# A change to a kernel

A Trainium2 kernel in raw Bass. Each change is traced through the code before it is run; then its result is given, and at the end why.

## The reference

~~~python
import numpy as np
import jax
import jax.numpy as jnp
def _softmax(x, axis=-1):
    return jax.nn.softmax(x, axis=axis)
def _gelu(x):
    return jax.nn.gelu(x, approximate=True)
def _silu(x):
    return jax.nn.silu(x)
def _sigmoid(x):
    return jax.nn.sigmoid(x)
def _layernorm(x, axis=-1, eps=1e-05):
    m = jnp.mean(x, axis=axis, keepdims=True)
    v = jnp.var(x, axis=axis, keepdims=True)
    return (x - m) / jnp.sqrt(v + eps)
def _scatter_add(tgt, idx, src, axis=0):
    return tgt.at[idx].add(src)
def _segment_sum(src, seg, n):
    return jax.ops.segment_sum(src, seg, n)
kernel_name = 'mk_adaln_d1_jaxref_r4_e3b618'
def setup_inputs(seed: int=0):
    np.random.seed(seed)
    _w = jnp.asarray
    def _L0_attn_setup():
        import jax, jax.numpy as jnp
        import numpy as np
        import math
        HIDDEN = 256
        key = jax.random.key(seed)
        kx, kq, kk, kv = jax.random.split(key, 4)
        B, S, H = (4, 1024, HIDDEN)
        scale = 1.0 / math.sqrt(H)
        x = jax.random.normal(kx, (B, S, H), dtype=jnp.float32)
        Wq = jax.random.normal(kq, (H, H), dtype=jnp.float32) * scale
        Wk = jax.random.normal(kk, (H, H), dtype=jnp.float32) * scale
        Wv = jax.random.normal(kv, (H, H), dtype=jnp.float32) * scale
        return {'x': x, 'Wq': Wq, 'Wk': Wk, 'Wv': Wv}
    _L0_attn_in = _L0_attn_setup()
    def _L0_ffn_setup():
        import jax, jax.numpy as jnp
        import numpy as np
        from jax import lax
        D = 256
        E = 8
        F = 1024
        TOP_K = 2
        key = jax.random.key(seed)
        ks = jax.random.split(key, 8)
        s = 0.02
        return {'x': jax.random.normal(ks[0], (4, 512, D), dtype=jnp.float32), 'gate_w': jax.random.normal(ks[1], (D, E), dtype=jnp.float32) * s, 'gate_b': jnp.zeros((E,), dtype=jnp.float32), 'w1': jax.random.normal(ks[2], (E, D, F), dtype=jnp.float32) * s, 'b1': jnp.zeros((E, F), dtype=jnp.float32), 'w2': jax.random.normal(ks[3], (E, F, D), dtype=jnp.float32) * s, 'b2': jnp.zeros((E, D), dtype=jnp.float32)}
    _L0_ffn_in = _L0_ffn_setup()
    _L0_c = _w((lambda *s: np.random.randn(*s).astype(np.float32) * 0.05)(8, 256))
    _L0_wmod = _w((lambda *s: np.random.randn(*s).astype(np.float32) * 0.05)(256, 6 * 256) * 256 ** (-0.5))
    _d = {'L0_attn_x': _L0_attn_in['x'], 'L0_attn_Wq': _L0_attn_in['Wq'], 'L0_attn_Wk': _L0_attn_in['Wk'], 'L0_attn_Wv': _L0_attn_in['Wv'], 'L0_ffn_gate_w': _L0_ffn_in['gate_w'], 'L0_ffn_gate_b': _L0_ffn_in['gate_b'], 'L0_ffn_w1': _L0_ffn_in['w1'], 'L0_ffn_b1': _L0_ffn_in['b1'], 'L0_ffn_w2': _L0_ffn_in['w2'], 'L0_ffn_b2': _L0_ffn_in['b2'], 'L0_c': _L0_c, 'L0_wmod': _L0_wmod}
    _x0 = _d['L0_attn_x']
    _d['L0_attn_x'] = jax.random.normal(jax.random.fold_in(jax.random.key(seed), 1), (8, 512, 256), dtype=_x0.dtype)
    del _x0
    return _d
def reference(L0_attn_x, L0_attn_Wq, L0_attn_Wk, L0_attn_Wv, L0_ffn_gate_w, L0_ffn_gate_b, L0_ffn_w1, L0_ffn_b1, L0_ffn_w2, L0_ffn_b2, L0_c, L0_wmod):
    def _L0_attn_ref(x, Wq, Wk, Wv):
        import jax, jax.numpy as jnp
        import numpy as np
        import math
        HIDDEN = 256
        B, S, H = x.shape
        q = jnp.einsum('bsh,oh->bso', x, Wq)
        k = jnp.einsum('bsh,oh->bso', x, Wk)
        v = jnp.einsum('bsh,oh->bso', x, Wv)
        scores = jnp.einsum('bqh,bkh->bqk', q, k) / jnp.sqrt(jnp.float32(H))
        causal = jnp.tril(jnp.ones((S, S), dtype=bool))
        scores = jnp.where(causal[None, :, :], scores, -jnp.inf)
        att = jax.nn.softmax(scores, axis=-1)
        return jnp.einsum('bqk,bkh->bqh', att, v)
    def _L0_ffn_ref(x, gate_w, gate_b, w1, b1, w2, b2):
        import jax, jax.numpy as jnp
        import numpy as np
        from jax import lax
        D = 256
        E = 8
        F = 1024
        TOP_K = 2
        B, S, _ = x.shape
        flat = x.reshape(-1, D)
        T = flat.shape[0]
        logits = flat @ gate_w + gate_b
        topv, topi = lax.top_k(logits, TOP_K)
        topw = jax.nn.softmax(topv.astype(jnp.float32), axis=-1).astype(x.dtype)
        routing = jnp.zeros_like(logits).at[jnp.arange(T)[:, None], topi].set(topw)
        def body(acc, params):
            W1e, b1e, W2e, b2e, we = params
            h = jax.nn.gelu(flat @ W1e + b1e, approximate=False)
            out = h @ W2e + b2e
            return (acc + out * we[:, None], None)
        init = jnp.zeros_like(flat)
        final, _ = lax.scan(body, init, (w1, b1, w2, b2, routing.T))
        return final.reshape(B, S, D)
    x = L0_attn_x
    mod = (_silu(L0_c) @ L0_wmod).reshape(L0_c.shape[0], 6, 1, -1)
    sa, ca, ga, sb, cb, gb = (mod[:, 0], mod[:, 1], mod[:, 2], mod[:, 3], mod[:, 4], mod[:, 5])
    ga = (2 * (ga >= 0) - 1) * jnp.maximum(jnp.abs(ga), 0.25)
    gb = (2 * (gb >= 0) - 1) * jnp.maximum(jnp.abs(gb), 0.25)
    h = _layernorm(x, axis=-1) * (1 + ca) + sa
    x = x + ga * _L0_attn_ref(h, L0_attn_Wq, L0_attn_Wk, L0_attn_Wv)
    h = _layernorm(x, axis=-1) * (1 + cb) + sb
    x = x + gb * _L0_ffn_ref(h, L0_ffn_gate_w, L0_ffn_gate_b, L0_ffn_w1, L0_ffn_b1, L0_ffn_w2, L0_ffn_b2)
    return x
_drawn_inputs = setup_inputs
def setup_inputs(seed=0):
    import zlib
    import numpy as np
    out = dict(_drawn_inputs(seed))
    spreads = {'L0_ffn_gate_b': (0.0, 0.49), 'L0_ffn_b1': (0.0, 0.8), 'L0_ffn_b2': (0.0, 0.45)}
    factors = {'L0_ffn_w1': 2.913, 'L0_ffn_w2': 2.717}
    for name, (base, spread) in spreads.items():
        noise = np.random.default_rng([zlib.crc32(name.encode()), seed]).standard_normal(out[name].shape)
        drawn = base * np.exp(spread * noise) if base else spread * noise
        out[name] = jnp.asarray(drawn.astype(out[name].dtype))
    for name, factor in factors.items():
        out[name] = (out[name] * factor).astype(out[name].dtype)
    return out
~~~

## The kernel

This version passes the check below. Parts that the changes do not touch are left out, as marked.

~~~python
from contextlib import ExitStack
import concourse.bass as bass
from concourse import mybir
from concourse.alu_op_type import AluOpType as ALU
F32 = mybir.dt.float32
F32R = mybir.dt.float32r
BF16 = mybir.dt.bfloat16
I32 = mybir.dt.int32
U32 = mybir.dt.uint32
ACT = mybir.ActivationFunctionType
AX = mybir.AxisListType
P = 128
B, S, D = 8, 512, 256
NB = S // P
KD = D // P
E, F = 8, 1024
KF = F // P
NT = B * S
TT = 256
TB = TT // P
CAP = NT + TT
TILES = 2 * NT // TT + E
GB, RW, ID, ROW = D, 2 * D, 2 * D + E, 2 * D + 2 * E
# ... lines 24 to 28 left out
class Batch:
    def __init__(self, val, half, pair):
        self.val, self.half, self.pair = val, half, pair
    def next(self):
        return Batch(self.val + 1, 1 - self.half, self.pair + self.half)
    def prev(self):
        return Batch(self.val - 1, 1 - self.half, self.pair - (1 - self.half))
def wait(eng, sem, count):
    if isinstance(count, int) and count <= 0:
        return
    eng.wait_ge(sem, count + 1)
def start(eng, *sems):
    for sem in sems:
        eng.sem_inc(sem, 1)
class Chain:
    def __init__(self, eng, sem, per, times):
        self.eng, self.sem, self.per, self.base, self.n = eng, sem, per, times * per, 0
    def so_far(self):
        return self.sem, self.base + self.n
    def step(self, ins):
        self.n += 1
        assert self.n <= self.per
        ins.then_inc(self.sem, 1)
    def done(self):
        wait(self.eng, *self.so_far())
# ... lines 54 to 63 left out
def there(b, more=0):
    return b is not None and not (isinstance(b.val, int) and b.val + more >= B)
# ... lines 66 to 71 left out
def layer(nc, x, Wq, Wk, Wv, gate_w, gate_b, w1, b1, w2, b2, c, wmod, out):
    ctx = ExitStack()
    with ctx:
# ... lines 75 to 78 left out
        lists = nc.dram_tensor("lists", [E * CAP, ROW], F32).ap()
# ... lines 80 to 99 left out
        def s1(name, shape, dt=F32):
            return sb(name, shape, dt, one)
# ... lines 102 to 118 left out
        gbias = s1("gbias", [P, NB, E])
# ... lines 120 to 128 left out
        xa = [s1(f"xa{n}", [P, NB, D]) for n in range(2)]
        xr = [s1(f"xr{n}", [P, NB, D]) for n in range(2)]
        mb = [s1(f"mb{n}", [P, 3, D]) for n in range(2)]
        mt = [s1(f"mt{n}", [P, 4]) for n in range(2)]
        xn = [s1(f"xn{n}", [P, NB, D]) for n in range(2)]
        st1 = s1("st1", [P, NB, 6])
        mv1 = s1("mv1", [P, NB, 2])
        ln1 = s1("ln1", [P, 4, NB])
        r1 = s1("r1", [P, NB])
        mean1 = s1("mean1", [P, NB])
        st2 = s1("st2", [P, NB, 6])
        mv2 = s1("mv2", [P, NB, 2])
        ln2 = s1("ln2", [P, 4, NB])
        r2 = s1("r2", [P, NB])
        hf = s1("hf", [P, KD, S])
        hh = [s1("hh0", [P, KD, S], F32R), batch1[0]]
# ... lines 145 to 156 left out
        rows = s1("rows", [P, 2 * NB, ROW])
        rows_i = rows[:, :, :].bitcast(I32)
# ... lines 159 to 166 left out
        before = s1("before", [P, NB + 1, E], BF16)
        dl = s1("dl", [P, NB])
        el = s1("el", [P, NB])
        wt = s1("wt", [P, 3, NB])
        ra = s1("ra", [P, NB, E])
# ... lines 172 to 177 stand in the diff
        cnti = s1("cnti", [1, 2, E], I32)
        unit = s1("unit", [1, E])
# ... lines 180 to 183 left out
        aux_i = aux[:, :, :].bitcast(I32)
# ... lines 185 to 192 left out
        ps = ctx.enter_context(nc.psum_tensor("ps", [P, 8, 512], F32))
        BANK_T, BANK_QA, BANK_QB, BANK_S, BANK_P, BANK_O = 0, 2, 3, 4, 6, 7
        BANK_H, BANK_Y, BANK_X, BANK_YT = 0, 4, 6, 7
        w_in = sem("w_in")
        consts = sem("consts")
        iotas = sem("iotas")
        setup_pe = sem("setup_pe")
        setup_act = sem("setup_act")
        setup_dve = sem("setup_dve")
        mod_out = sem("mod_out")
        xa_in = [sem(f"xa_in{n}") for n in range(2)]
        xr_in = [sem(f"xr_in{n}") for n in range(2)]
        mb_in = [sem(f"mb_in{n}") for n in range(2)]
        gb_in = [sem(f"gb_in{n}") for n in range(2)]
        x1_out = [sem(f"x1_out{n}") for n in range(2)]
        scattered = [sem(f"scattered{n}") for n in range(2)]
        rows_free = sem("rows_free")
        mt_ready = sem("mt_ready")
        l1a, l1b, l2a, l2b = sem("l1a"), sem("l1b"), sem("l2a"), sem("l2b")
        l1_act, l2_act = sem("l1_act"), sem("l2_act")
        xn_ready = sem("xn_ready")
        t_done = sem("t_done")
        h_full = sem("h_full")
        h_hi, h_lo = sem("h_hi"), sem("h_lo")
        q_done, q_hi, q_lo = sem("q_done"), sem("q_hi"), sem("q_lo")
        v_done, v_hi, v_lo = sem("v_done"), sem("v_hi"), sem("v_lo")
        s_done, neg_max, p_exp = sem("s_done"), sem("neg_max"), sem("p_exp")
        pt_done, pt_hi, pt_lo = sem("pt_done"), sem("pt_hi"), sem("pt_lo")
        o_done, r_inv, o_scaled = sem("o_done"), sem("r_inv"), sem("o_scaled")
        x1_ready = sem("x1_ready")
        h2_mid, h2_ready = sem("h2_mid"), sem("h2_ready")
        gt_done, g_full = sem("gt_done"), sem("g_full")
        lg_done, lg_read = sem("lg_done"), sem("lg_read")
        ra_s, rb_s, rc_s = sem("ra_s"), sem("rb_s"), sem("rc_s")
        el_done = sem("el_done")
        ps_done, ps_read = sem("ps_done"), sem("ps_read")
        cnt_done, tab_s = sem("cnt_done"), sem("tab_s")
# ... lines 230 to 233 left out
        w_hi, w_lo = sem("w_hi"), sem("w_lo")
# ... lines 235 to 237 left out
        x_hi, x_lo = sem("x_hi"), sem("x_lo")
        m1_done, g_act, g_hi, g_lo = sem("m1_done"), sem("g_act"), sem("g_hi"), sem("g_lo")
        m2_done, y_act, yt_done, y_sc = sem("m2_done"), sem("y_act"), sem("yt_done"), sem("y_sc")
        added = sem("added")
# ... lines 242 to 248 stand in the diff
            eng.wait_ge(over, 4)
        def tile_range(eng, e):
            def load(col, low, high):
                at = tab[0:1, col:col + 1] if isinstance(col, int) else tab[0:1, bass.ds(col, 1)]
                return eng.value_load(at, min_val=low, max_val=high)
            return load(e + 0, 0, TILES - 1), load(e + 1, 1, TILES), load(e + 9, 0, E * CAP)
        def wait_alone(eng, *waits):
            for sm, n in waits:
                (eng.wait_ge if any(sm is d for d in dma_sems) else lambda *w: wait(eng, *w))(sm, n)
            eng.sem_inc(passed, 1)
        @block.sync
        def _(sp):
            for dst, src in (
# ... lines 262 to 266 left out
                (gw[:, :, :], gate_w.rearrange("(j p) e -> p j e", p=P)),
                (rows80[0:E * KF, :], b1.rearrange("e (j p) -> (e j) p", p=P)),
# ... lines 269 to 275 stand in the diff
            def load_xa(b):
                sp.dma_start(xa[b.half][:, :, :], at(xb, b.val).rearrange("a p i d -> p (a i) d")) \
                  .then_inc(xa_in[b.half], 16)
            def load_stage(e):
                sp.dma_start(stage1[:, :, :], at(w1, e).rearrange("a (j p) f -> p (a j) f", p=P)).then_inc(st_in, 16)
                sp.dma_start(stage2[:, :, :], at(w2, e).rearrange("a (j p) d -> p (a j) d", p=P)).then_inc(st_in, 16)
            first = Batch(0, 0, 0)
            load_xa(first)
            load_xa(first.next())
            wait(sp, setup_dve, SETUP_MODS)
            sp.dma_start(modd, mods[:, :, :].rearrange("b m d -> b (m d)")).then_inc(mod_out, 16)
            load_stage(0)
            sp.wait_ge(mod_out, 16)
            def load_batch(b):
                sp.dma_start(xr[b.half][:, :, :], at(xb, b.val).rearrange("a p i d -> p (a i) d")) \
                  .then_inc(xr_in[b.half], 16)
                sp.dma_start(mb[b.half][:, :, :].rearrange("p m d -> p (m d)"),
                             at(modd, b.val)[:, 2 * D:5 * D].rearrange("a d -> (a d)").partition_broadcast(P)).then_inc(mb_in[b.half], 16)
            def load_gb(b):
                sp.dma_start(rows[:, b.half * NB:(b.half + 1) * NB, GB:GB + D],
                             at(modd, b.val)[:, 5 * D:6 * D].rearrange("a d -> (a d)").partition_broadcast(P)
                             .unsqueeze(1).to_broadcast([P, NB, D])).then_inc(gb_in[b.half], 16)
# ... lines 298 to 309 stand in the diff
                        sp.wait_ge(x1_out[g.half], 16 * (g.pair + 1))
                    load_batch(a)
                if b is not None:
# ... lines 313 to 327 stand in the diff
                  .then_inc(pad_out, 16)
            sp.wait_ge(pad_out, 16 * E)
            def load_xt(row):
                sp.dma_start(xt[:, :, :], lists[bass.ds(row, TT), 0:D].rearrange("(s p) d -> p s d", p=P)) \
                  .then_inc(xt_in, 16)
            def expert(e, half, later):
                lo, hi, base = tile_range(sp, e)
                with sp.Fori(lo, hi) as g:
                    row = nc.s_assert_within(sp.snap(g * TT + base), 0, E * CAP - TT,
                                             skip_runtime_bounds_check_because="a list's tiles lie within it")
                    wait(sp, x_done, g)
                    load_xt(row)
                if later == 2:
                    wait(sp, w_lo, 2 * e + 4)
                    load_stage(e + 2)
            over_experts(sp, expert)
            total = sp.value_load(tab[0:1, E:E + 1], min_val=E, max_val=TILES)
            wait(sp, x_done, total)
# ... lines 346 to 354 stand in the diff
            pool.memset(trib[:, :], 0.0).then_inc(consts, 1)
            pool.memset(onesb[:, :], 1.0).then_inc(consts, 1)
            pool.wait_ge(consts, 5)
            pool.affine_select(out=ident[:, :], in_=ident[:, :], compare_op=ALU.not_equal, fill=1.0,
                               base=0, pattern=[[-1, P]], channel_multiplier=1).then_inc(consts, 1)
            pool.affine_select(out=identb[:, :], in_=identb[:, :], compare_op=ALU.not_equal, fill=1.0,
                               base=0, pattern=[[-1, P]], channel_multiplier=1).then_inc(consts, 1)
            pool.affine_select(out=maskb[:, :], in_=maskb[:, :], compare_op=ALU.is_ge, fill=MASKED,
                               base=0, pattern=[[-1, P]], channel_multiplier=1).then_inc(consts, 1)
            pool.affine_select(out=trib[:, :], in_=trib[:, :], compare_op=ALU.is_ge, fill=1.0,
                               base=0, pattern=[[-1, P]], channel_multiplier=1).then_inc(consts, 1)
            pool.iota(iota8[:, :, :], [[0, NB], [1, E]], base=0, channel_multiplier=0,
                      allow_small_or_imprecise_dtypes=True).then_inc(iotas, 1)
            pool.iota(ecap[:, :, :], [[0, NB], [1, E]], base=0, channel_multiplier=0,
# ... lines 369 to 376 stand in the diff
                wait(pool, w_hi, 2 * (e + 1))
                pool.tensor_tensor(w1l[half][:, :, :], stage1[:, :, :], w1h[half][:, :, :].bitcast(F32),
# ... lines 379 to 392 stand in the diff
            def residual(b, i):
                wait(pool, o_scaled, NB * b.val + i + 1)
                if i == 0:
# ... lines 396 to 431 stand in the diff
            pool.wait_ge(pad_out, 16 * E)
            for half in range(2):
                pool.wait_ge(x1_out[half], 16 * (B // 2))
            def add_rows(g):
                wait_alone(pool, (y_sc, 2 * g + 2))
                for s in range(TB):
                    pool.indirect_dma_start(
# ... lines 439 to 442 left out
                pool.sem_inc(y_free, 1)
            def expert(e, half, later):
                lo, hi, base = tile_range(pool, e)
# ... lines 446 to 448 left out
                with pool.Fori(lo, hi) as g:
# ... lines 450 to 452 left out
                    pool.dma_start(aux[:, :, :], lists[bass.ds(row, TT), D:ROW]
                                   .rearrange("(s p) d -> p s d", p=P)).then_inc(aux_in, 16)
            over_experts(pool, expert)
            total = pool.value_load(tab[0:1, E:E + 1], min_val=E, max_val=TILES)
# ... lines 457 to 463 stand in the diff
            def seed(b, sem_in, per, buf, sem_out):
                wait(act, sem_in, per * (b.val + 1))
# ... lines 466 to 478 stand in the diff
                wait(act, pt_done, NB * b.val + i - 1)
                act.activation(pr[i % 2][:, 0:(i + 1) * P], ps[:, BANK_S + i % 2, 0:(i + 1) * P], ACT.Exp,
                               bias=nmax[:, i:i + 1], accum_out=rsum[:, i:i + 1]).then_inc(p_exp, 1)
            def probs_hi(b, i):
                wait(act, pt_done, NB * b.val + i + 1)
                wait(act, o_done, NB * b.val + i - 1)
                act.activation(pth[i % 2][:, 0:i + 1, :],
                               ps[:, BANK_P, 0:(i + 1) * P].rearrange("p (j q) -> p j q", q=P),
                               ACT.Copy).then_inc(pt_hi, 1)
            def queries_hi(b, m):
                wait(act, q_done, KD * b.val + m + 1)
                wait(act, s_done, NB * (b.val - 1))
                act.activation(qh[b.half][:, m, :], ps[:, BANK_QA + m, :], ACT.Copy).then_inc(q_hi, 1)
            def values_hi(b, p):
                wait(act, v_done, 2 * b.val + p + 1)
                wait(act, o_done, NB * (b.val - 1))
                act.activation(vh[b.half][:, 2 * p:2 * p + 2, :],
                               ps[:, BANK_QA + p, :].rearrange("p (i d) -> p i d", i=2), ACT.Copy).then_inc(v_hi, 1)
            def h2T(b):
                wait(act, gt_done, b.val + 1)
                wait(act, lg_done, b.val)
                for j in range(KD):
                    act.activation(h2f[:, j, :], ps[:, BANK_T + j, :], ACT.Copy).then_inc(g_full, 1)
            def exp_gap(b):
                wait(act, ra_s, RA * (b.val + 1))
                wait(act, rb_s, RB * b.val)
                act.activation(el[:, :], dl[:, :], ACT.Exp).then_inc(el_done, 1)
# ... lines 506 to 543 stand in the diff
            act.preload_act_table_set("gelu_and_others")
            wait(act, el_done, B)
            act.sem_inc(over, 1)
            phase_over(act)
            def tokens_hi(n):
                wait(act, x_done, n)
                act.activation(xth[:, :, :], ps[:, BANK_X, :].rearrange("p (j t) -> p j t", j=KD), ACT.Copy) \
                   .then_inc(x_hi, 1)
            tokens_hi(1)
            def expert(e, half, later):
                lo, hi, base = tile_range(act, e)
                wait(act, b_cur, e + 1)
                with act.Fori(lo, hi) as g:
                    for j in range(KF):
                        wait(act, m1_done, KF * g + j + 1)
                        act.activation(gf[:, j, :], ps[:, BANK_H + j % 4, 0:TT], ACT.Gelu,
                                       bias=bcur[half][:, j:j + 1]).then_inc(g_act, 1)
# ... lines 561 to 563 left out
                    for j in range(KD):
                        act.activation(yT[:, j, :], ps[:, BANK_Y + j, 0:TT], ACT.Identity,
                                       bias=bcur[half][:, KF + j:KF + j + 1]).then_inc(y_act, 1)
# ... lines 567 to 573 stand in the diff
            dve.wait_ge(consts, 9)
            dve.wait_ge(setup_pe, 1)
            ch.step(dve.tensor_copy(cT[:, :, :], ps[:, 0, 0:KD * B].rearrange("p (j b) -> p j b", j=KD)))
            dve.wait_ge(setup_act, 1)
            ch.step(dve.tensor_scalar(ecT[:, :, :], ecT[:, :, :], 1.0, None, ALU.add))
            ch.done()
# ... lines 580 to 609 left out
            ch.done()
            ch.step(dve.tensor_tensor(wvl[:, :, :], wv_ps, wvh[:, :, :].bitcast(F32), ALU.subtract))
            ch.step(dve.tensor_copy(biasT[:, :], ps[:, 0, 16:16 + E * (KF + KD)]))
            ch.step(dve.memset(before[:, NB, :], 0.0))
# ... lines 614 to 622 stand in the diff
                                  ALU.add).then_inc(b_cur, 1)
# ... lines 624 to 634 left out
            def refine(ln, r, chain):
                chain.step(dve.tensor_tensor(ln[:, 3, :], ln[:, 2, :], ln[:, 2, :], ALU.mult))
                chain.done()
                chain.step(dve.scalar_tensor_tensor(ln[:, 3, :], ln[:, 3, :], -0.5, ln[:, 0, :], ALU.mult, ALU.mult))
                chain.done()
                chain.step(dve.scalar_tensor_tensor(r[:, :], ln[:, 3, :], 1.5, ln[:, 2, :], ALU.add, ALU.mult))
            def norm1_a(b):
                wait(dve, xn_ready, NB * b.val)
                dve.wait_ge(xa_in[b.half], 16 * (b.pair + 1))
# ... lines 644 to 658 stand in the diff
                                  ALU.subtract).then_inc(q_lo, 1)
            def values_lo(b, p):
                wait(dve, v_hi, 2 * b.val + p + 1)
                dve.tensor_tensor(vl[b.half][:, 2 * p:2 * p + 2, :],
                                  ps[:, BANK_QA + p, :].rearrange("p (i d) -> p i d", i=2),
                                  vh[b.half][:, 2 * p:2 * p + 2, :].bitcast(F32), ALU.subtract).then_inc(v_lo, 1)
            def row_max(b, i):
                wait(dve, s_done, NB * b.val + i + 1)
                dve.tensor_reduce(nmax[:, i:i + 1], ps[:, BANK_S + i % 2, 0:(i + 1) * P], AX.X, ALU.max,
                                  negate=True).then_inc(neg_max, 1)
            def probs_lo(b, i):
                wait(dve, pt_hi, NB * b.val + i + 1)
                dve.tensor_tensor(ptl[i % 2][:, 0:i + 1, :],
                                  ps[:, BANK_P, 0:(i + 1) * P].rearrange("p (j q) -> p j q", q=P),
                                  pth[i % 2][:, 0:i + 1, :].bitcast(F32), ALU.subtract).then_inc(pt_lo, 1)
            def scale_out(b, i):
                wait(dve, o_done, NB * b.val + i + 1)
                if i == 0:
                    dve.wait_ge(mb_in[b.half], 16 * (b.pair + 1))
                dve.reciprocal(rinv[:, i:i + 1], rsum[:, i:i + 1]).then_inc(r_inv, 1)
                wait(dve, r_inv, NB * b.val + i + 1)
                wait(dve, x1_ready, NB * (b.val - 1) + i + 1)
                dve.scalar_tensor_tensor(ob[:, i, :], ps[:, BANK_O, (i % 2) * D:(i % 2 + 1) * D], rinv[:, i:i + 1],
                                         mb[b.half][:, 0, :], ALU.mult, ALU.mult).then_inc(o_scaled, 1)
# ... lines 683 to 742 left out
            def route_c(b):
                chain = Chain(dve, rc_s, RC, b.val)
                wait(dve, ps_done, b.val + 1)
                dve.tensor_tensor(pos[:, :, :], ps[:, BANK_QA, 0:NB * E].rearrange("p (i e) -> p i e", e=E),
                                  ecap[:, :, :], ALU.add).then_inc(ps_read, 1)
                wait(dve, ps_read, b.val + 1)
                chain.step(dve.tensor_tensor(pt1[:, 0, :, :], pos[:, :, :], o1[:, :, :], ALU.mult))
                chain.step(dve.tensor_tensor(pt1[:, 1, :, :], pos[:, :, :], o2[:, :, :], ALU.mult))
                chain.done()
# ... lines 752 to 802 stand in the diff
                    route_a(g)
# ... lines 804 to 810 stand in the diff
                    route_c(g)
            over_batches(dve, iteration)
            tc = Chain(dve, tab_s, N_TAB, 0)
            dve.wait_ge(cnt_done, 1)
            tc.step(dve.tensor_copy(cnt[:, 0, :], ps[0:1, BANK_S, 0:E]))
            tc.done()
# ... lines 817 to 853 left out
            def expert(e, half, later):
                lo, hi, base = tile_range(dve, e)
# ... lines 856 to 875 left out
        def _(pe):
            start(pe, t_done, q_done, v_done, s_done, pt_done, o_done, gt_done, lg_done, ps_done, x_done,
                      m1_done, m2_done, yt_done)
            def three(out_, wh, wl, xh, xl, start, stop):
                pe.matmul(out_, wh, xh, start=start, stop=False)
# ... lines 881 to 887 stand in the diff
            pe.transpose(ps[:, 0, 16:16 + rb80], rows80[:, :], ident[0:rb80, 0:rb80]).then_inc(setup_pe, 1)
            wait(pe, setup_dve, SETUP_SILU)
            for n in range(3):
                for j in range(KD):
                    mm = pe.matmul(ps[0:B, 3 + n, :], cT[:, j, :], wmod_s[:, j, n * 512:(n + 1) * 512],
# ... lines 893 to 909 left out
            def tokens_T(b):
                wait(pe, xn_ready, NB * (b.val + 1))
                wait(pe, g_full, KD * (b.val - 2))
                for i in range(NB):
                    for j in range(KD):
                        mm = pe.transpose(ps[:, BANK_T + j, i * P:(i + 1) * P],
                                          xn[b.half][:, i, j * P:(j + 1) * P], ident[:, :])
                mm.then_inc(t_done, 1)
            def queries(b, m):
                wait(pe, h_lo, b.val + 1)
                if m == 0:
                    wait(pe, ps_read, b.val - 2)
                    wait(pe, v_lo, 2 * b.val - 1)
                else:
                    wait(pe, v_lo, 2 * b.val)
                    wait(pe, lg_read, b.val - 2)
                for j in range(KD):
                    mm = three(ps[:, BANK_QA + m, :], mh[:, j, m * P:(m + 1) * P], ml[:, j, m * P:(m + 1) * P],
                               hh[b.half][:, j, :], hl[b.half][:, j, :], j == 0, j == KD - 1)
                mm.then_inc(q_done, 1)
# ... lines 930 to 943 left out
            def scores(b, i):
                if i == 0:
                    wait(pe, q_lo, KD * (b.val + 1))
                wait(pe, p_exp, NB * b.val + i - 1)
                n = max(2, i + 1) * P
                tok = slice(i * P, (i + 1) * P)
                bank = ps[:, BANK_S + i % 2, :]
                for j in range(KD):
                    q_hi_, q_lo_ = qh[b.half][:, j, tok], ql[b.half][:, j, tok]
                    pe.matmul(bank[:, 0:n], q_hi_, hh[b.half][:, j, 0:n], start=(j == 0), stop=False)
                    if j == 0:
                        pe.matmul(bank[:, tok], identb[:, :], maskb[:, :], start=False, stop=False)
                    pe.matmul(bank[:, 0:n], q_hi_, hl[b.half][:, j, 0:n], start=False, stop=False)
                    mm = pe.matmul(bank[:, 0:n], q_lo_, hh[b.half][:, j, 0:n], start=False, stop=(j == KD - 1))
                mm.then_inc(s_done, 1)
            def probs_T(b, i):
                wait(pe, p_exp, NB * b.val + i + 1)
                wait(pe, pt_lo, NB * b.val + i)
                for j in range(i + 1):
                    mm = pe.transpose(ps[:, BANK_P, j * P:(j + 1) * P], pr[i % 2][:, j * P:(j + 1) * P], ident[:, :])
                mm.then_inc(pt_done, 1)
            def attend(b, i):
                wait(pe, pt_lo, NB * b.val + i + 1)
                if i == 0:
                    wait(pe, v_lo, 2 * (b.val + 1))
                wait(pe, o_scaled, NB * b.val + i)
                o = ps[:, BANK_O, (i % 2) * D:(i % 2 + 1) * D]
                for j in range(i + 1):
                    pe.matmul(o, pth[i % 2][:, j, :], vh[b.half][:, j, :], start=(j == 0), stop=False)
                    pe.matmul(o, pth[i % 2][:, j, :], vl[b.half][:, j, :], start=False, stop=False)
                    mm = pe.matmul(o, ptl[i % 2][:, j, :], vh[b.half][:, j, :], start=False, stop=(j == i))
                mm.then_inc(o_done, 1)
# ... lines 976 to 993 left out
            def places(b):
                wait(pe, ra_s, RA * (b.val + 1))
                n = b.val + 3
                wait(pe, v_lo, 2 * (min(n, B) if isinstance(n, int) else n) - 1)
# ... lines 998 to 1001 left out
            def iteration(k, a, b, g):
                if k is None:
                    tokens_T(a)
                    for m in range(KD):
                        queries(a, m)
# ... lines 1007 to 1031 stand in the diff
                    logits(g)
# ... lines 1033 to 1039 stand in the diff
            over_batches(pe, iteration)
            pe.matmul(ps[:, BANK_S, 0:E], onesb[:, :], before[:, NB, :], start=True, stop=True).then_inc(cnt_done, 1)
            pe.wait_ge(cnt_done, 1)
            pe.sem_inc(over, 1)
# ... lines 1044 to 1051 left out
            def result_T(g):
                wait(pe, y_act, KD * g)
# ... lines 1054 to 1078 left out
            def expert(e, half, later):
                lo, hi, base = tile_range(pe, e)
                wait_alone(pe, (w_lo, 2 * e + 2))
# ... lines 1082 to 1092 left out
            total = pe.value_load(tab[0:1, E:E + 1], min_val=E, max_val=TILES)
            result_T(total)
# ... lines 1095 to 1102 stand in the diff
    import numpy as np
    import concourse.bacc as bacc
# ... lines 1105 to 1115 left out
~~~

## The check

Each version is built for the chip and then run in the instruction-level simulator with its race detector on. The run must end, and the outputs must be finite and agree with the reference within bounds. A version can fail by a data race, a semaphore race, a deadlock, NaN or inf, wrong values, a read of memory that it has not written, or a refusal by the build. The simulator fills memory that was never written with NaN and refuses most reads of bytes that still belong to an earlier tile.

## Change 1, to the kernel above

~~~diff
--- before.py
+++ after.py
@@ -172,6 +172,7 @@
         rb = s1("rb", [P, NB, E])
         pos = s1("pos", [P, NB, E])
         pt1 = s1("pt1", [P, 2, NB, E])
+        numbers = s1("numbers", [P, 2 * NB], I32)
         slotf = s1("slotf", [P, 2, NB])
         slots = [s1(f"slots{n}", [P, 2, NB], I32) for n in range(2)]
         cnt = s1("cnt", [1, 4, E])
@@ -242,7 +243,7 @@
         y_free = sem("y_free")
         dma_sems = [*xa_in, *xr_in, *mb_in, *gb_in, *x1_out, *scattered, added, aux_in, xt_in, st_in]
         clear = sem("clear")
-        L1A, L1B, L2A, L2B, RA, RB, RC = 9, 3, 9, 3, 18, 6, 5
+        L1A, L1B, L2A, L2B, RA, RB, RC = 9, 4, 9, 3, 18, 6, 6
         N_TAB = 10
         block = ctx.enter_context(nc.Block())
         def phase_over(eng):
@@ -269,7 +270,7 @@
                 (rows80[E * KF:E * (KF + KD), :], b2.rearrange("e (j p) -> (e j) p", p=P)),
             ):
                 sp.dma_start(dst, src).then_inc(w_in, 16)
-            for i in range(2, NB):
+            for i in range(NB):
                 sp.dma_start(gbias[:, i, :], gate_b.partition_broadcast(P)).then_inc(w_in, 16)
             def at(ap, v):
                 return ap[bass.ds(v, 1)]
@@ -298,12 +299,16 @@
             def iteration(k, a, b, g):
                 if k is None:
                     load_batch(a)
+                    load_gb(a.next())
                     wait(sp, xn_ready, NB)
                     load_xa(a.next().next())
                     return
                 if there(k, 3):
                     wait(sp, xn_ready, NB * (k.val + 2))
                     load_xa(k.next().next().next())
+                if g is not None:
+                    wait(sp, rows_free, g.val)
+                    load_gb(g)
                 if a is not None:
                     if g is not None:
                         wait(sp, h2_ready, NB * (g.val + 1))
@@ -313,15 +318,13 @@
                     wait(sp, x1_ready, NB * (b.val + 1))
                     sp.dma_start(at(outb, b.val).rearrange("a p i d -> p (a i) d"), xr[b.half][:, :, :]) \
                       .then_inc(x1_out[b.half], 16)
-                    wait(sp, rows_free, b.val)
-                    load_gb(b)
             over_batches(sp, iteration)
             wait(sp, w_lo, 2)
             load_stage(1)
             phase_over(sp)
             for half in range(2):
                 sp.wait_ge(x1_out[half], 16 * (B // 2))
-                sp.wait_ge(scattered[half], SCATTERED(B // 2 - 1))
+                sp.wait_ge(scattered[half], 16 * 2 * NB * (B // 2 + half))
             with sp.Fori(0, E) as e:
                 end = sp.value_load(tab[0:1, bass.ds(e + 17, 1)], min_val=0, max_val=E * CAP - TT)
                 sp.dma_start(lists[bass.ds(end, TT), :].rearrange("(s p) c -> p s c", p=P), pad[:, :, :]) \
@@ -346,9 +349,7 @@
             load_xt(0)
         @block.gpsimd
         def _(pool):
-            start(pool, xn_ready, h_lo, x1_ready, w_lo, rows_free, y_free)
-            for n in range(2):
-                pool.dma_start(gbias[:, n, :], gate_b.partition_broadcast(P)).then_inc(scattered[n], 16)
+            start(pool, h_lo, x1_ready, w_lo, rows_free, y_free)
             pool.memset(ident[:, :], 0.0).then_inc(consts, 1)
             pool.memset(maskb[:, :], 0.0).then_inc(consts, 1)
             pool.memset(identb[:, :], 0.0).then_inc(consts, 1)
@@ -369,8 +370,10 @@
                       allow_small_or_imprecise_dtypes=True).then_inc(iotas, 1)
             pool.memset(rows[:, :, RW:ROW], 0.0).then_inc(iotas, 1)
             pool.memset(pad[:, :, :], 0.0).then_inc(iotas, 1)
-            pool.wait_ge(iotas, 4)
-            pool.iota(rows_i[:, :, ID], [[P, 2 * NB]], base=-2 * S, channel_multiplier=1).then_inc(iotas, 1)
+            pool.memset(rows[:, NB:2 * NB, 0:D], 0.0).then_inc(iotas, 1)
+            pool.memset(slots[1][:, :, :], E * CAP).then_inc(iotas, 1)
+            pool.wait_ge(iotas, 6)
+            pool.iota(numbers[:, :], [[P, 2 * NB]], base=-2 * S, channel_multiplier=1).then_inc(iotas, 1)
             pool.iota(pad[:, :, :].bitcast(I32)[:, :, ID], [[0, TB]], base=FAR, channel_multiplier=0).then_inc(iotas, 1)
             pool.tensor_scalar(ecap[:, :, :], ecap[:, :, :], float(CAP), 0.0, ALU.mult, ALU.add).then_inc(iotas, 1)
             def split_rest(e, half):
@@ -379,14 +382,9 @@
                                    ALU.subtract).then_inc(w_lo, 1)
                 pool.tensor_tensor(w2l[half][:, :, :], stage2[:, :, :], w2h[half][:, :, :].bitcast(F32),
                                    ALU.subtract).then_inc(w_lo, 1)
-            def normalise(b):
-                wait_alone(pool, (l1b, L1B * (b.val + 1)), (xa_in[b.half], 16 * (b.pair + 1)),
-                           (t_done, b.val - 1))
-                for i in range(NB):
-                    pool.tensor_scalar(xn[b.half][:, i, :], xa[b.half][:, i, :], mv1[:, i, 0:1], r1[:, i:i + 1],
-                                       ALU.subtract, ALU.mult).then_inc(xn_ready, 1)
             def hT_rest(b):
-                wait(pool, h_hi, b.val + 1)
+                wait(pool, h_hi, KD * (b.val + 1))
+                wait(pool, h_full, KD * (b.val + 1))
                 wait(pool, s_done, NB * (b.val - 1))
                 pool.tensor_tensor(hl[b.half][:, :, :], hf[:, :, :], hh[b.half][:, :, :].bitcast(F32),
                                    ALU.subtract).then_inc(h_lo, 1)
@@ -396,36 +394,43 @@
                     pool.wait_ge(xr_in[b.half], 16 * (b.pair + 1))
                 pool.tensor_tensor(xr[b.half][:, i, :], xr[b.half][:, i, :], ob[:, i, :], ALU.add) \
                     .then_inc(x1_ready, 1)
-            def scatter(b):
+            def scatter_begin(b):
                 wait_alone(pool, (rc_s, RC * (b.val + 1)), (rb_s, RB * (b.val + 1)),
-                           (h2_ready, NB * (b.val + 1)), (gb_in[b.half], 16 * (b.pair + 1)))
-                last = b.prev()
-                wait_alone(pool, (scattered[last.half], SCATTERED(last.pair)))
-                pool.sem_inc(rows_free, 1)
-                for i in range(NB):
-                    for pick in range(2):
-                        pool.indirect_dma_start(
-                            lists, bass.IndirectOffsetOnAxis(ap=slots[b.half][:, pick, i:i + 1], axis=0),
-                            rows[:, b.half * NB + i, :], None).then_inc(scattered[b.half], 16)
+                           (h2_ready, NB * (b.val + 1)))
+                wait_alone(pool, (gb_in[b.half], 16 * (b.pair + 1 + b.half)))
+            def scatter(b, i):
+                for pick in range(2):
+                    pool.indirect_dma_start(
+                        lists, bass.IndirectOffsetOnAxis(ap=slots[b.half][:, pick, i:i + 1], axis=0),
+                        rows[:, b.half * NB + i, :], None, bounds_check=E * CAP - 1, oob_is_err=False) \
+                        .then_inc(scattered[b.half], 16)
             def iteration(k, a, b, g):
                 if k is None:
-                    normalise(a)
                     hT_rest(a)
-                    normalise(a.next())
                     split_rest(0, 0)
                     return
+                gone = g.prev() if g is not None else None
+                if gone is not None:
+                    scatter_begin(gone)
+                    scatter(gone, 0)
+                    scatter(gone, 1)
                 if a is not None:
                     hT_rest(a)
                 for i in range(NB):
                     if b is not None:
                         residual(b, i)
-                    if i == 1 and there(a, 1):
-                        normalise(a.next())
-                if g is not None:
-                    scatter(g)
+                    if gone is not None and i < 2:
+                        scatter(gone, 2 + i)
+                if gone is not None:
+                    wait_alone(pool, (scattered[gone.half], 16 * 2 * NB * (gone.pair + 1 + gone.half)))
+                    pool.sem_inc(rows_free, 1)
             over_batches(pool, iteration)
+            last = Batch(B - 1, (B - 1) % 2, (B - 1) // 2)
+            scatter_begin(last)
+            for i in range(NB):
+                scatter(last, i)
             for half in range(2):
-                pool.wait_ge(scattered[half], SCATTERED(B // 2 - 1))
+                pool.wait_ge(scattered[half], 16 * 2 * NB * (B // 2 + half))
             pool.engine_nop().then_inc(over, 1)
             phase_over(pool)
             pool.wait_ge(clear, 5)
@@ -457,7 +462,7 @@
             add_rows(total)
         @block.scalar
         def _(act):
-            start(act, h_full, q_hi, v_hi, p_exp, pt_hi, g_full, el_done, l1_act, l2_act, x_hi, g_act, y_act)
+            start(act, xn_ready, h_hi, h_full, q_hi, v_hi, p_exp, pt_hi, g_full, el_done, l1_act, l2_act, x_hi, g_act, y_act)
             act.preload_act_table_set("natural_log_exp_and_others")
             wait(act, setup_dve, 1)
             act.activation(ecT[:, :, :], cT[:, :, :], ACT.Exp, scale=-1.0).then_inc(setup_act, 1)
@@ -466,13 +471,23 @@
                 act.activation(buf[:, 1, :], buf[:, 0, :], ACT.Ln, bias=0.0).then_inc(sem_out, 1)
                 wait(act, sem_out, 2 * b.val + 1)
                 act.activation(buf[:, 2, :], buf[:, 1, :], ACT.Exp, scale=-0.5).then_inc(sem_out, 1)
+            def normalise(b):
+                wait(act, l1b, L1B * (b.val + 1))
+                act.wait_ge(xa_in[b.half], 16 * (b.pair + 1))
+                wait(act, t_done, b.val - 1)
+                for i in range(NB):
+                    act.activation(xn[b.half][:, i, :], xa[b.half][:, i, :], ACT.Identity,
+                                   bias=mean1[:, i:i + 1], scale=r1[:, i:i + 1]).then_inc(xn_ready, 1)
             def hT(b):
                 wait(act, mt_ready, b.val + 1)
                 wait(act, t_done, b.val + 1)
                 wait(act, h_lo, b.val)
+                wait(act, s_done, NB * (b.val - 1))
                 for j in range(KD):
-                    act.activation(hf[:, j, :], ps[:, BANK_T + j, :], ACT.Identity,
-                                   bias=mt[b.half][:, j:j + 1], scale=mt[b.half][:, KD + j:KD + j + 1]) \
+                    sa, ca = mt[b.half][:, j:j + 1], mt[b.half][:, KD + j:KD + j + 1]
+                    act.activation(hh[b.half][:, j, :], ps[:, BANK_T + j, :], ACT.Identity, bias=sa, scale=ca) \
+                       .then_inc(h_hi, 1)
+                    act.activation(hf[:, j, :], ps[:, BANK_T + j, :], ACT.Identity, bias=sa, scale=ca) \
                        .then_inc(h_full, 1)
             def exps(b, i):
                 wait(act, neg_max, NB * b.val + i + 1)
@@ -506,38 +521,44 @@
             def iteration(k, a, b, g):
                 if k is None:
                     seed(a, l1a, L1A, ln1, l1_act)
+                    normalise(a)
+                    seed(a.next(), l1a, L1A, ln1, l1_act)
                     hT(a)
+                    normalise(a.next())
                     for m in range(KD):
                         queries_hi(a, m)
                     for p in range(2):
                         values_hi(a, p)
-                    seed(a.next(), l1a, L1A, ln1, l1_act)
                     return
-                if g is not None:
-                    seed(g, l2a, L2A, ln2, l2_act)
-                if a is not None:
-                    hT(a)
                 if b is not None:
                     exps(b, 0)
                     exps(b, 1)
                     probs_hi(b, 0)
+                if g is not None:
+                    seed(g, l2a, L2A, ln2, l2_act)
+                if a is not None:
+                    hT(a)
+                if b is not None:
                     exps(b, 2)
                     probs_hi(b, 1)
+                    exps(b, 3)
                 if a is not None:
                     queries_hi(a, 0)
-                    queries_hi(a, 1)
-                    if there(a, 1):
-                        seed(a.next(), l1a, L1A, ln1, l1_act)
+                if b is not None:
+                    probs_hi(b, 2)
+                if there(a, 1):
+                    seed(a.next(), l1a, L1A, ln1, l1_act)
                 if g is not None:
                     h2T(g)
-                if b is not None:
-                    exps(b, 3)
-                    probs_hi(b, 2)
+                if a is not None:
+                    queries_hi(a, 1)
+                if there(a, 1):
+                    normalise(a.next())
+                if b is not None:
+                    probs_hi(b, 3)
                 if a is not None:
                     values_hi(a, 0)
                     values_hi(a, 1)
-                if b is not None:
-                    probs_hi(b, 3)
                 if g is not None:
                     exp_gap(g)
             over_batches(act, iteration)
@@ -567,7 +588,7 @@
             over_experts(act, expert)
         @block.vector
         def _(dve):
-            start(dve, setup_dve, tab_s, mt_ready, l1a, l1b, l2a, l2b, h_hi, q_lo, v_lo, neg_max, pt_lo, r_inv, o_scaled,
+            start(dve, setup_dve, tab_s, mt_ready, l1a, l1b, l2a, l2b, q_lo, v_lo, neg_max, pt_lo, r_inv, o_scaled,
                        h2_mid, h2_ready, lg_read, ra_s, rb_s, rc_s, ps_read, w_hi, b_cur, w_cur, x_lo, g_hi,
                        g_lo, y_sc)
             ch = Chain(dve, setup_dve, 64, 0)
@@ -614,9 +635,7 @@
             ch.step(dve.memset(unit[:, :], 1.0))
             ch.done()
             assert ch.n == SETUP_ALL, ch.n
-            dve.wait_ge(iotas, 7)
-            for n in range(2):
-                dve.wait_ge(scattered[n], 16)
+            dve.wait_ge(iotas, 9)
             def prepare(e, half):
                 dve.tensor_scalar(bcur[half][:, 0:KF], biasT[:, bass.ds(e * KF, KF)], 0.0, None, ALU.add)
                 dve.tensor_scalar(bcur[half][:, KF:KF + KD], biasT[:, bass.ds(e * KD + E * KF, KD)], 0.0, None,
@@ -644,15 +663,14 @@
                 spread(b, xa, st1, mv1, ln1, Chain(dve, l1a, L1A, b.val))
             def norm1_b(b):
                 wait(dve, l1_act, 2 * b.val + 2)
-                refine(ln1, r1, Chain(dve, l1b, L1B, b.val))
+                chain = Chain(dve, l1b, L1B, b.val)
+                refine(ln1, r1, chain)
+                chain.done()
+                chain.step(dve.scalar_tensor_tensor(mean1[:, :], mv1[:, :, 0], -1.0, r1[:, :], ALU.mult, ALU.mult))
             def mod_columns(b):
                 wait(dve, h_full, KD * (b.val - 1))
                 src = modT[:, :, b.val:b.val + 1] if isinstance(b.val, int) else modT[:, :, bass.ds(b.val, 1)]
                 dve.tensor_scalar(mt[b.half][:, :].unsqueeze(2), src, 0.0, None, ALU.add).then_inc(mt_ready, 1)
-            def hT_hi(b):
-                wait(dve, h_full, KD * (b.val + 1))
-                wait(dve, s_done, NB * (b.val - 1))
-                dve.tensor_copy(hh[b.half][:, :, :], hf[:, :, :]).then_inc(h_hi, 1)
             def queries_lo(b, m):
                 wait(dve, q_hi, KD * b.val + m + 1)
                 dve.tensor_tensor(ql[b.half][:, m, :], ps[:, BANK_QA + m, :], qh[b.half][:, m, :].bitcast(F32),
@@ -752,51 +770,54 @@
                 chain.step(dve.tensor_reduce(slotf[:, :, :], pt1[:, :, :, :], AX.X, ALU.add))
                 chain.done()
                 chain.step(dve.tensor_copy(slots[b.half][:, :, :], slotf[:, :, :]))
-                ids = rows_i[:, b.half * NB:(b.half + 1) * NB, ID]
-                chain.step(dve.tensor_scalar(ids, ids, float(2 * S), None, ALU.add))
+                own = slice(b.half * NB, (b.half + 1) * NB)
+                chain.step(dve.tensor_scalar(numbers[:, own], numbers[:, own], float(2 * S), None, ALU.add))
+                chain.done()
+                chain.step(dve.tensor_copy(rows_i[:, own, ID], numbers[:, own]))
             def iteration(k, a, b, g):
                 more = there(a, 1)
                 if k is None:
                     norm1_a(a)
                     mod_columns(a)
                     norm1_b(a)
-                    hT_hi(a)
+                    norm1_a(a.next())
+                    norm1_b(a.next())
                     for m in range(KD):
                         queries_lo(a, m)
                     for p in range(2):
                         values_lo(a, p)
-                    norm1_a(a.next())
-                    norm1_b(a.next())
                     prepare(0, 0)
                     return
+                if a is not None:
+                    mod_columns(a)
+                if b is not None:
+                    row_max(b, 0)
+                    row_max(b, 1)
                 if g is not None:
                     norm2_a(g)
-                if a is not None:
-                    mod_columns(a)
-                if b is not None:
-                    row_max(b, 0)
-                    row_max(b, 1)
-                if a is not None:
-                    hT_hi(a)
+                if b is not None:
+                    probs_lo(b, 0)
+                    row_max(b, 2)
+                    probs_lo(b, 1)
+                    scale_out(b, 0)
                 if g is not None:
                     norm2_b(g)
                 if b is not None:
-                    probs_lo(b, 0)
-                    scale_out(b, 0)
-                    row_max(b, 2)
-                    probs_lo(b, 1)
+                    row_max(b, 3)
                     scale_out(b, 1)
                 if more:
                     norm1_a(a.next())
                 if a is not None:
                     queries_lo(a, 0)
-                    queries_lo(a, 1)
+                if b is not None:
+                    probs_lo(b, 2)
                 if more:
                     norm1_b(a.next())
-                if b is not None:
-                    row_max(b, 3)
-                    probs_lo(b, 2)
+                if a is not None:
+                    queries_lo(a, 1)
+                if b is not None:
                     scale_out(b, 2)
+                    probs_lo(b, 3)
                 if a is not None:
                     values_lo(a, 0)
                 if g is not None:
@@ -804,7 +825,6 @@
                 if a is not None:
                     values_lo(a, 1)
                 if b is not None:
-                    probs_lo(b, 3)
                     scale_out(b, 3)
                 if g is not None:
                     route_b(g)
@@ -881,7 +901,7 @@
                 pe.matmul(out_, wh, xl, start=False, stop=False)
                 return pe.matmul(out_, wl, xh, start=False, stop=stop)
             pe.wait_ge(consts, 9)
-            pe.wait_ge(w_in, 16 * (8 + NB - 2))
+            pe.wait_ge(w_in, 16 * (8 + NB))
             for j in range(KD):
                 pe.transpose(ps[:, 0, j * B:(j + 1) * B], c_s[:, j * P:(j + 1) * P], ident[0:B, 0:B])
             rb80 = E * (KF + KD)
@@ -1007,25 +1027,29 @@
                     for p in range(2):
                         values(a, p)
                     return
-                if a is not None:
-                    tokens_T(a)
                 if b is not None:
                     scores(b, 0)
                     scores(b, 1)
+                if a is not None:
+                    tokens_T(a)
+                if b is not None:
                     probs_T(b, 0)
-                    attend(b, 0)
                     scores(b, 2)
                     probs_T(b, 1)
+                    attend(b, 0)
+                    scores(b, 3)
                     attend(b, 1)
                 if a is not None:
                     queries(a, 0)
-                    queries(a, 1)
+                if b is not None:
+                    probs_T(b, 2)
                 if g is not None:
                     h2_T(g)
-                if b is not None:
-                    scores(b, 3)
-                    probs_T(b, 2)
+                if a is not None:
+                    queries(a, 1)
+                if b is not None:
                     attend(b, 2)
+                    probs_T(b, 3)
                 if a is not None:
                     values(a, 0)
                 if g is not None:
@@ -1033,7 +1057,6 @@
                 if a is not None:
                     values(a, 1)
                 if b is not None:
-                    probs_T(b, 3)
                     attend(b, 3)
                 if g is not None:
                     places(g)
@@ -1095,8 +1118,6 @@
 SETUP_SILU = 4
 SETUP_MODS = SETUP_SILU + 3 + 8
 SETUP_ALL = SETUP_MODS + 8
-def SCATTERED(pair):
-    return 16 + 16 * 2 * NB * (pair + 1)
 _INS = ["L0_attn_x", "L0_attn_Wq", "L0_attn_Wk", "L0_attn_Wv", "L0_ffn_gate_w", "L0_ffn_gate_b",
         "L0_ffn_w1", "L0_ffn_b1", "L0_ffn_w2", "L0_ffn_b2", "L0_c", "L0_wmod"]
 def kernel(**inputs):
~~~

### Trace

1. Hunks in order.
- New SBUF `numbers` [P, 8] int32, 32 B per partition.
- `L1B` 3→4, `RC` 5→6.
- All `gbias` loads go to SP on `w_in`.
- SP loads `gb` once in the prologue for batch 1, and later for `g` instead of `b`.
- Final `scattered` counts are rewritten.
- Pool gives up `xn_ready` and the `gbias` DMAs. It gains two memsets, `numbers` replaces the iota into `rows_i`, and `iotas` goes 7→9.
- `normalise` moves from Pool to ACT.
- `scatter` runs one batch later, for `gone = g.prev()`, with a bounds check.
- ACT writes both `hh` (`h_hi`) and `hf` (`h_full`); `hT_hi` leaves DVE.
- DVE adds `mean1` and the `numbers` copy.
- ACT, DVE and PE iterations are reordered.
- The PE `w_in` count changes, and `SCATTERED` is deleted.

2. Counts.
- `refine` has three steps and the `mean1` step makes 4 = `L1B`.
- `route_c` has 2 products, a reduce, the slots copy, the numbers add and the rows copy: 6 = `RC`.
- `iotas`: iota8, ecap, two old memsets and two new ones give 6, matching `pool.wait_ge(iotas, 6)`. Three more give 9, matching DVE.
- `w_in`: two more DMAs than before, so 8+NB against the old 8+NB-2. DVE reaches `gbias` through `setup_pe`, which PE raises only after the full `w_in` count.
- Started semaphores: `xn_ready` and `h_hi` move to ACT's `start`, once each.

3. Batch roles. `load_xa(k+3)` in the loop and `load_xa(a+2)` in the prologue give a=k+1, b=k, g=k-1. The first g is 0, so gone is Batch(-1, half 1, pair -1). Does this dummy scatter read or wait for something absent?
- Waits: `RC*0`, `RB*0` and `NB*0` are met by the start value or skipped. `gb_in[1]` needs 16*(-1+1+1)=16, supplied by `load_gb(a.next())` in the prologue.
- Data: `rows[:, NB:2*NB]` columns 0:D and RW:ROW are memset, and D:2D is that DMA. ID=520 lies in RW..ROW = 512..528.
- Indices: `slots[1]` is E*CAP=34816, beyond `E*CAP - 1`, with `oob_is_err=False`, so nothing is written.
- End of the Pool iteration: `scattered[1]` ≥ 16*8*1 = 128, from eight DMAs of 16. This assumes a skipped row leaves the completion increment in place; the Trainium skill says all 16 engines post for SWDGE whatever the shape, and does not treat skipped rows.
- Closed, except for that assumption.

4. Later scatter counts.
- gone=0: `scattered[0]` 128. gone=1: half 1, pair 0, 16*8*2=256, dummy plus batch 1.
- Last is Batch(7,1,3): `gb_in[1]` 16*5=80, from the prologue and batches 1, 3, 5, 7.
- Final waits: 128*4=512 for half 0 and 128*5=640 for half 1, equal to the issued totals on both Pool and SP.
- Each batch is awaited in full before the next, so no two batches share a semaphore in flight.

5. `rows_free`. Old: at the end of iteration g, count g+1 meant scatters up to g-1 were complete. New: at the end of iteration g, count g+1 follows the wait for gone=g-1. The meaning is identical.
- SP's `wait(sp, rows_free, g.val)` therefore guarantees scatters up to g-2 before `load_gb(g)`. For g=1 that includes the dummy, which also read half 1.
- It also proves the earlier `gb_in` of that half was consumed, so no two `gb` loads overlap on one semaphore.
- DVE's guard for writing `rows` in norm2 and routing is in left-out lines. Any wait on `rows_free` there keeps its meaning.

6. Token numbers. `numbers[p,n]` = -1024+128n+p. After adding 1024 for batch 0, n=0..3 gives 0..511; batch 1 has n=4..7, giving 512..1023. Batch 2 adds 1024 to half 0, giving 1024 and up. `chain.done()` stands between the add and the copy. Values stay far below 2^24, so the int32 add is exact. The memset of ID is overwritten before each real scatter, through `rc_s`.

7. Normalise on ACT. Out = r·x + (-mean·r), with `mean1` = mv1·(-1)·r1. This equals (x-mean)·r.
- Is `r1` or `mean1` overwritten early? `norm1_a(b)` waits `xn_ready` NB*b, so batch b-1 is fully normalised before `norm1_b(b)` writes.
- `xn[half]` is guarded by `t_done` b-1. `load_xa(k+3)` waits `xn_ready` NB*(k+2), batch k+1 done.
- `mean1` has shape [P, NB], a legal pointer bias per column. Closed.

8. `hh` and `hf` on ACT. The `hh` half was last used by batch b-2, and `wait(act, s_done, NB*(b-1))` covers its scores. Its values matmuls are earlier on PE, whose matmuls complete in order per the Trainium skill's TensorE page.
- `hf` waits `h_lo` b. Pool waits both `h_hi` and `h_full` at 2(b+1), then raises `h_lo`, which PE queries need.
- `mt` reuse: `mod_columns(a)` waits for `h_full`. The `hh` read of batch a-2 is also behind q_lo(a-2) → q_hi → q_done → h_lo → `h_hi`.
- BANK_T: `tokens_T(a)` follows queries(a-1), so hT(a-1) is complete; `g_full` 2(a-2) covers h2T of g-1. `h2_T(g)` still follows `queries(a, 0)`, which waits h_lo(a), after both ACT reads.

9. Prologue order. DVE norm1_a(1) needs normalise(0), which ACT runs right after seed(0). ACT seed(1) needs norm1_a(1), available. hT(0) needs tokens_T(0), whose only need is xn_ready 4. norm1_b(1) needs seed(1), and normalise(1) needs `l1b` 8. Queries follow on all three. No cycle.

10. Middle iteration, first half. PE scores 0 and 1 → DVE row_max 0 and 1 → ACT exps 0 and 1 → PE tokens_T(a), probs_T 0 → ACT probs_hi 0. DVE norm2_a(g) then enables ACT seed(g); hT(a) has its t_done.
- PE scores 2 needs p_exp 4b+1, met. DVE probs_lo 0, row_max 2 → ACT exps 2. PE probs_T 1 → ACT probs_hi 1 → DVE probs_lo 1.
- PE attend 0 → DVE scale_out 0 → PE attend 1; scores 3 needs exps 1, met. DVE norm2_b, row_max 3 → ACT exps 3.

11. Middle iteration, second half. queries(a,0) needs Pool hT_rest(a), which stands behind scatter_begin(gone), whose inputs are all from the previous iteration. Then queries_hi 0, queries_lo 0; probs_T 2 → probs_hi 2 → probs_lo 2.
- ACT seed(next) → DVE norm1_b. PE h2_T(g) → ACT h2T. queries 1 → queries_hi 1. normalise(next) needs norm1_b, already passed on DVE.
- DVE queries_lo 1, then scale_out 2 with PE attend 2. probs_T 3 → probs_hi 3 → probs_lo 3. values 0, route_a with logits, values 1, attend 3, places.
- Each wait points back to something issued. No cycle.

12. PSUM and buffer reuse under the new order. scores(b,3) on bank 5 waits p_exp 4b+2, so exps 1 finished. Bank 6 is guarded by pt_lo, bank 7 by o_scaled. `pr[i%2]` waits pt_done of i-2, `pth` waits o_done of i-2.
- `rsum` column i is rewritten by exps(b,i) after row_max(b,i), which DVE runs after the previous batch's reciprocal was awaited. All closed.

13. SP. Waits per iteration: xn_ready (previous), rows_free (previous Pool iteration), h2_ready(g), x1_out[g.half], x1_ready(b). The needed `mb[a]` and `xr[a]` arrive for the next iteration. Pool's gb wait for gone uses a load from the iteration before. No cycle.

14. Weighing. No printed line produces a failure. The riskiest new access is the dummy scatter of half 1; the memsets, the prologue `load_gb` and the rows_free count of step 5 close it. Remaining risk: the left-out norm2 guard on `rows`, and completion of skipped rows. The forecast is a pass.

Verdict before the run: it passes the check (chance of passing: 82 in 100).

### Result

The version passed the check.

## Why change 1 passed

A near version produced NaN or inf:

~~~text
NonfiniteError: rows has 128 nan elements, 0.1893939393939394%
~~~

From that version to this one:

~~~diff
--- before.py
+++ after.py
@@ -173,4 +173,5 @@
         pos = s1("pos", [P, NB, E])
         pt1 = s1("pt1", [P, 2, NB, E])
+        numbers = s1("numbers", [P, 2 * NB], I32)
         slotf = s1("slotf", [P, 2, NB])
         slots = [s1(f"slots{n}", [P, 2, NB], I32) for n in range(2)]
@@ -243,5 +244,5 @@
         dma_sems = [*xa_in, *xr_in, *mb_in, *gb_in, *x1_out, *scattered, added, aux_in, xt_in, st_in]
         clear = sem("clear")
-        L1A, L1B, L2A, L2B, RA, RB, RC = 9, 4, 9, 3, 18, 6, 5
+        L1A, L1B, L2A, L2B, RA, RB, RC = 9, 4, 9, 3, 18, 6, 6
         N_TAB = 10
         block = ctx.enter_context(nc.Block())
@@ -373,5 +374,5 @@
             pool.memset(slots[1][:, :, :], E * CAP).then_inc(iotas, 1)
             pool.wait_ge(iotas, 6)
-            pool.iota(rows_i[:, :, ID], [[P, 2 * NB]], base=-2 * S, channel_multiplier=1).then_inc(iotas, 1)
+            pool.iota(numbers[:, :], [[P, 2 * NB]], base=-2 * S, channel_multiplier=1).then_inc(iotas, 1)
             pool.iota(pad[:, :, :].bitcast(I32)[:, :, ID], [[0, TB]], base=FAR, channel_multiplier=0).then_inc(iotas, 1)
             pool.tensor_scalar(ecap[:, :, :], ecap[:, :, :], float(CAP), 0.0, ALU.mult, ALU.add).then_inc(iotas, 1)
@@ -770,6 +771,8 @@
                 chain.done()
                 chain.step(dve.tensor_copy(slots[b.half][:, :, :], slotf[:, :, :]))
-                ids = rows_i[:, b.half * NB:(b.half + 1) * NB, ID]
-                chain.step(dve.tensor_scalar(ids, ids, float(2 * S), None, ALU.add))
+                own = slice(b.half * NB, (b.half + 1) * NB)
+                chain.step(dve.tensor_scalar(numbers[:, own], numbers[:, own], float(2 * S), None, ALU.add))
+                chain.done()
+                chain.step(dve.tensor_copy(rows_i[:, own, ID], numbers[:, own]))
             def iteration(k, a, b, g):
                 more = there(a, 1)
~~~

The new `scatter_begin(gone)` and `scatter(gone, i)` run once with `gone` = batch -1. They read `rows` half 1 before `route_c` has ever advanced its token numbers. The bounds check drops the writes, because `slots[1]` holds `E * CAP`, but the source is still read as F32.

In the near version the iota wrote into `rows_i[:, :, ID]` from `base=-2 * S`. For the first dummy row, n = 4, that gives -512 to -385. As fp32 bit patterns, all of these are NaN. The message fits: one source is 128 × 528 = 67,584 elements, and 128 NaN are 0.18939 %, one column. The message names `rows` but no instruction, so the first dummy scatter is the likely reader.

This version keeps the negative numbers in the separate I32 tile `numbers`. `pool.memset(rows[:, :, RW:ROW], 0.0)` leaves the ID column zero. `route_c` adds 1024 in `numbers`, and only then does `chain.step(dve.tensor_copy(rows_i[:, own, ID], numbers[:, own]))` write values of 0 or more, which are finite patterns. `RC` = 6 makes `scatter_begin` wait for that copy.

The kernel before the change held the same negative patterns, but it scattered a batch only after `route_c` had added `2 * S`. The deciding rule, a check for non-finite values in what is read, comes from the message.

The trace in hindsight. Step 3 decided it: it found the batch -1 scatter and the memset covering ID = 520. Step 6 computed the negative start values and their shift to 0 and above. Neither step asked what a negative int32 is when `rows` is read as F32, so the reason `numbers` exists was missed. 

The result settles, for the simulator only, that skipped rows still let `scattered[1]` reach 128, and that the left-out guard on `rows` in the norm2 code holds. On the chip the completion of skipped rows is not run. The batch roles in step 3 rest partly on the left-out `over_batches`.

To carry over. When a software pipeline gains a dummy first trip that reads a buffer early, check the initial bits of every column under the dtype of the read. Negative int32 values in an F32 tile can be NaN even when every write is bounds-checked away.
